# A change to a kernel

A Trainium2 kernel in raw Bass for eight cores. Each change is traced through the code before it is run; then its result is given, and at the end why.

## The inputs

From the reference program:

~~~python
kernel_name = 'mk_recurrent_d1_jaxref_1024_a8fac0'
~~~

The reference program's inputs, by name, type and shape, before any split over the cores:

~~~text
L0_attn_hidden_states: float32 [16, 2048, 1024]
L0_attn_x0_mu: float32 [1024]
L0_attn_x0_w: float32 [160, 1024]
L0_attn_x2_w: float32 [1024, 160]
L0_attn_x_bias: float32 [5, 1024]
L0_attn_r_w: float32 [512, 1024]
L0_attn_w_w1: float32 [64, 1024]
L0_attn_w_w2: float32 [512, 64]
L0_attn_w_b2: float32 [512]
L0_attn_k_w: float32 [512, 1024]
L0_attn_v_w: float32 [1024, 1024]
L0_attn_g_w: float32 [1024, 1024]
L0_attn_bonus: float32 [4, 128]
L0_attn_gn_w: float32 [1024]
L0_attn_gn_b: float32 [1024]
L0_attn_o_w: float32 [1024, 1024]
L0_ffn_w_gate: int32 [3072, 1024]
L0_ffn_w_up: int32 [3072, 1024]
L0_ffn_w_down: int32 [1024, 3072]
~~~

## The kernel

This version passes the check below. Parts that the changes do not touch are left out, as marked.

~~~python
import numpy as np
import concourse.bass as bass
import concourse.mybir as mybir
from concourse.bass_utils import run_bass_kernel_spmd
F32 = mybir.dt.float32
BF16 = mybir.dt.bfloat16
I32 = mybir.dt.int32
U8 = mybir.dt.uint8
AF = mybir.ActivationFunctionType
ALU = mybir.AluOpType
AX = mybir.AxisListType
B, L, D = 16, 2048, 1024
NCORES = 8
SPC = B // NCORES
T = 512
NMT = L // T
NST = T // 128
TH = T // 2
NC = D // 128
KD, VD, NH, DK, DV, CH = 512, 1024, 4, 128, 256, 32
GLR, LR, HHID = 64, 32, 3072
NHC = HHID // 128
EPS = 1e-5
INV127 = 1.0 / 127.0
NCH = T // CH
W33 = NCH * 33
def host_consts():
    t = np.arange(128)
    sel = np.tile((t[:, None] < t[None, :]).astype(np.uint8), (1, NH))
    ident = np.zeros((128, 64), np.int32)
    ident[t, t // 2] = np.where(t % 2, 0x3F800000, 0x3F80)
    return {"c_ident": ident, "c_sel": sel}
IR, IW, IK, IV, IG = 0, 1, 2, 3, 4
# ... lines 34 to 36 left out
    def lhsT_tiles(w):
        o, i = w.shape
        return np.ascontiguousarray(w.T.reshape(i // 128, 128, o).transpose(1, 0, 2))
    def halves(w):
        return np.stack([lhsT_tiles(w[0:512]), lhsT_tiles(w[512:1024])])
# ... lines 42 to 74 left out
WSHAPES = {
# ... lines 76 to 86 left out
N_MT = SPC * NMT
LAST = N_MT - 1
NGU = 6
NWD = 5
RING = ["r", "k", "v0", "v1", "g0", "g1", "o0", "o1"]
LAST_CAST_GU = [3 if h < 4 else 2 + (h + h // 4) % 4 for h in range(NHC)]
LAST_CAST_RING = [3, 3, 3, 3, 4, 4, 1, 1]
LAST_CAST = 5
XB0 = 4
MIX_POS = {IW: 0, IR: 1, IK: 2, IV: 3, IG: 4}
XIN_SLOT = {IW: 0, IR: 1, IK: 0, IV: 1, IG: 0}
def tally(uses):
    casts = plain = kept = 0
    for i, last in uses:
        if i <= last:
            casts += 1
            kept += i == last
        else:
            plain += 1
    return casts, plain, kept
def gu_counts(it, hc):
    return tally([(i, LAST_CAST_GU[h]) for i in range(it + 1)
                  for h in range(hc % NGU, NHC, NGU) if (i, h) <= (it, hc)])
def ring_counts(it, j):
    return tally([(i, LAST_CAST_RING[h]) for i in range(it + 1)
                  for h in range(j % 4, 8, 4) if (i, h) <= (it, j)])
def wd_index(it, half, g):
    return 8 * it + 4 * half + g
def wd_counts(n):
    uses = range(n % NWD, n + 1, NWD)
    return sum(m < 8 for m in uses), sum(m >= 8 for m in uses)
def by_dma(it):
    return it >= XB0
def xn_pe(n):
    return min(n, 4 * (XB0 + 1))
def xn_dma(n):
    return n - xn_pe(n)
def og_pe(n):
    return min(n, 4 * XB0) + max(0, n - (4 * LAST + 2))
def og_dma(n):
    return n - og_pe(n)
def build_program():
    nc = bass.Bass("TRN2", target_bir_lowering=False,
                   dynamic_dma_scratch_size=4096)
    x_d = nc.dram_tensor("x", [SPC, L, D], F32, kind="ExternalInput").ap()
    out_d = nc.dram_tensor("out", [SPC, L, D], F32, kind="ExternalOutput").ap()
    wdr = {n: nc.dram_tensor(n, shp, dt, kind="ExternalInput").ap()
           for n, (shp, dt) in WSHAPES.items()}
    kept_gu = nc.dram_tensor("kept_gu", [NHC, 128, 2, NC, 128], BF16).ap()
    kept_ring = nc.dram_tensor("kept_ring", [8, 128, NC, 512], BF16).ap()
    kept_wd = nc.dram_tensor("kept_wd", [2, 4, 128, 6, 512], BF16).ap()
    ring_src = [wdr["w_r"], wdr["w_k"], wdr["w_v"][0], wdr["w_v"][1],
                wdr["w_g"][0], wdr["w_g"][1], wdr["w_o"][0], wdr["w_o"][1]]
    A = nc.alloc_sbuf_tensor
    sb_ring = A("sb_ring", [128, 4, NC, 512], BF16)
    sb_wx0 = A("sb_wx0", [128, NC, 160], BF16)
    sb_wxw = A("sb_wxw", [128, NC, 2, LR], BF16)
# ... lines 144 to 152 left out
    sb_sel = A("sb_sel", [128, NH * 128], U8)
    sb_wd = A("sb_wd", [128, NWD, 6, 512], BF16)
    sb_gu = A("sb_gu", [128, NGU, 2, NC, 128], BF16)
    sb_hall = A("sb_hall", [128, NHC, T], BF16)
    sb_xnT = A("sb_xnT", [128, NC, T], BF16)
# ... lines 158 to 218 left out
    PB = [nc.alloc_psum_tensor("PB%d" % i, [128, 512], F32) for i in range(8)]
    GB = [PB[0], PB[2]]
    UB = [PB[1], PB[3]]
    PM = PB[4:8]
    P_mt = PB[2]
    P_tr = PB[3][:].bitcast(BF16)
    P_first = [PB[2][:].bitcast(BF16), P_tr]
    P_o = [PB[4], PB[5]]
    P_w = [PB[6], PB[7]]
    P_og = PB[6][:].bitcast(BF16)
    sems = {}
    def S(name):
        if name not in sems:
            sems[name] = nc.alloc_semaphore(name)
        return sems[name]
    (d_id, d_cst, d_x0w, d_x2w, d_w2c, d_gn) = (
        S("d_" + n) for n in ("id", "cst", "x0w", "x2w", "w2c", "gn"))
    d_x = [S("d_x0"), S("d_x1")]
    d_res = [S("d_res%d" % t) for t in range(NST)]
    d_out = [S("d_out%d" % t) for t in range(NST)]
    d_gu = [S("d_gu%d" % i) for i in range(NGU)]
    d_ring = [S("d_ring%d" % i) for i in range(4)]
    d_wd = [S("d_wd%d" % i) for i in range(NWD)]
    l_gu = [S("l_gu%d" % i) for i in range(NGU)]
    l_ring = [S("l_ring%d" % i) for i in range(4)]
    l_wd = [S("l_wd%d" % i) for i in range(NWD)]
    k_gu = [S("k_gu%d" % i) for i in range(NGU)]
    k_ring = [S("k_ring%d" % i) for i in range(4)]
    k_wd = [S("k_wd%d" % i) for i in range(8)]
    (a_stat, a_x5, a_silu, a_h1, a_q, a_k, a_we, a_exE, a_exI, a_exS, a_dd,
     a_v, a_g, a_D, a_ksT, a_ogT) = (S("a_" + n) for n in (
         "stat", "x5", "silu", "h1", "q", "k", "we", "exE", "exI", "exS", "dd",
         "v", "g", "D", "ksT", "ogT"))
    (v_init, v_xnt, v_xnT, v_xin0, v_mx, v_xin, v_h, v_qk, v_dg, v_scan, v_suf,
     v_fac, v_S, v_o, v_sel, v_bn, v_og, v_sg, v_out) = (
         S("v_" + n) for n in (
             "init", "xnt", "xnT", "xin0", "mx", "xin", "h", "qk", "dg", "scan",
             "suf", "fac", "S", "o", "sel", "bn", "og", "sg", "out"))
    (t_xn, t_gu, t_x0, t_mx, t_w1, t_r, t_k, t_w2, t_dg, t_v, t_g, t_mt, t_ks,
     t_o, t_ow, t_wd, t_D, t_og, t_O) = (S("t_" + n) for n in (
         "xn", "gu", "x0", "mx", "w1", "r", "k", "w2", "dg", "v", "g", "mt",
         "ks", "o", "ow", "wd", "D", "og", "O"))
    p_ln, p_gn, p_mean, p_msq, p_var, p_ve = (
        S("p_" + n) for n in ("ln", "gn", "mean", "msq", "var", "ve"))
    d_rep = {n: S("d_rep%d" % n) for n in (IR, IK, IV, IG)}
    d_xp = [S("d_xp0"), S("d_xp1")]
    d_xt, d_og = [S("d_xt0"), S("d_xt1")], [S("d_og0"), S("d_og1")]
    p_init, v_lbn = S("p_init"), S("v_lbn")
    d_sel, v_ones, t_gnb, a_gnb, a_wx = (S("d_sel"), S("v_ones"), S("t_gnb"), S("a_gnb"), S("a_wx"))
    with nc.Block() as pre:
        first_x = d_x + d_xp
        all_sems = [s_ for s_ in sems.values() if s_ not in first_x + [d_id]]
        n_sp = len(all_sems) // 10
        @pre.sync
        def _(e):
            for j in range(NST):
                e.sem_clear(first_x[j])
                e.dma_start(x_first[j], x_d[0, j * 128:(j + 1) * 128, :]
                            ).then_inc(first_x[j], 16)
            for s_ in all_sems[:n_sp]:
                e.sem_clear(s_)
        @pre.gpsimd
        def _(e):
            for s_ in all_sems[n_sp::4]:
                e.sem_clear(s_)
        @pre.scalar
        def _(e):
            e.sem_clear(d_id)
            e.dma_start(sb_id[:].bitcast(I32), wdr["c_ident"]).then_inc(d_id, 16)
            for s_ in all_sems[n_sp + 1::4]:
                e.sem_clear(s_)
        @pre.vector
        def _(e):
            for s_ in all_sems[n_sp + 2::4]:
                e.sem_clear(s_)
        @pre.tensor
        def _(e):
            for s_ in all_sems[n_sp + 3::4]:
                e.sem_clear(s_)
    def tok(it, t):
        s, m = divmod(it, NMT)
        return s, slice(m * T + t * 128, m * T + (t + 1) * 128)
    def og_by_dma(it, t):
        return by_dma(it) and not (it == LAST and t >= 2)
    def ogT(it, t):
        if og_by_dma(it, t) and t % 2:
            return sb_q[:].rearrange("p h t -> p (h t)")[:, 0:1024].rearrange(
                "p (c t) -> p c t", c=NC)
        return sb_ogT[:]
    def wait_dma_pairs(e, pair, count):
        for p in range(2):
            if (count + 1 - p) // 2:
                e.wait_ge(pair[p], 16 * ((count + 1 - p) // 2))
    def wait_xn_blocks(e, n):
        wait_dma_pairs(e, d_xt, xn_dma(n))
        if not xn_dma(n):
            e.wait_ge(v_xnT, n)
    def wait_og_blocks(e, n):
        wait_dma_pairs(e, d_og, og_dma(n))
        e.wait_ge(a_ogT, og_pe(n))
    def out_banks(it, t):
        return PB[2:4] if it == LAST and t == 2 else P_o
    def d_unit(u):
        return (u % 4, u // 4)
    def wait_down_done(e, n):
        k, g = divmod(n, 4)
        if g < 3:
            e.wait_ge(t_wd, 3 * k + g + 1)
        else:
            e.wait_ge(t_D, 4 * k + 4)
    def sync_program(e):
        def load_x(it, j):
            n = 4 * it + j
            s, ts = tok(it, j)
            if j < 2:
                e.wait_ge(t_v, 8 * it)
            else:
                e.wait_ge(v_xnt, n - 1)
            e.dma_start(x_ln[j % 2], x_d[s, ts, :]).then_inc(d_x[j % 2], 16)
        def load_res(it, t):
            s, ts = tok(it, t)
            if t < 2:
                e.wait_ge(t_g, 8 * (it + 1))
            else:
                e.wait_ge(t_D, 8 * it + 5)
            e.dma_start(res[t], x_d[s, ts, :]).then_inc(d_res[t], 16)
        def store_out(it, t):
            s, ts = tok(it, t)
            e.wait_ge(v_out, 4 * it + t + 1)
            if it == LAST and t == 3:
                e.dma_start(out_d[s, ts, 0:512], res[t][:, 0:512]
                            ).then_inc(d_out[t], 16)
                e.wait_ge(v_out, 4 * it + t + 2)
                e.dma_start(out_d[s, ts, 512:1024], res[t][:, 512:1024]
                            ).then_inc(d_out[t], 16)
                return
            e.dma_start(out_d[s, ts, :], res[t]).then_inc(d_out[t], 16)
        def replicate_x5(it, n):
            if n == IG:
                e.wait_ge(t_mx, 10 * it + 2 * MIX_POS[IR] + 2)
            else:
                e.wait_ge(a_x5, it + 1)
            for j in range(4):
                e.dma_start(x5_rep[n][32 * j:32 * j + 32, :], x5_src[n]
                            ).then_inc(d_rep[n], 16)
        def keep_gu(it, hc):
            if it != LAST_CAST_GU[hc]:
                return
            e.wait_ge(d_gu[hc % NGU], 16 * gu_counts(it, hc)[0])
            e.dma_start(kept_gu[hc], sb_gu[:, hc % NGU]
                        ).then_inc(k_gu[hc % NGU], 16)
        def keep_ring(it, j):
            if it != LAST_CAST_RING[j]:
                return
            e.wait_ge(d_ring[j % 4], 32 * ring_counts(it, j)[0])
            e.dma_start(kept_ring[j], sb_ring[:, j % 4]
                        ).then_inc(k_ring[j % 4], 16)
        def keep_wd(it, half, g):
            if it:
                return
            n = wd_index(it, half, g)
            e.wait_ge(d_wd[n % NWD], 32 * wd_counts(n)[0])
            e.dma_start(kept_wd[half, g], sb_wd[:, n % NWD]
                        ).then_inc(k_wd[n], 16)
        def transpose_xn(it, j):
            n = 4 * it + j
            e.wait_ge(v_xnt, n + 1)
            if j == 0:
                e.wait_ge(t_gu, NHC * it)
                e.wait_ge(v_xin, 5 * it)
            e.dma_start_transpose(sb_xnT[:, :, 128 * j:128 * j + 128],
                                  xnt[j % 2]).then_inc(d_xt[j % 2], 16)
        def transpose_og(it, t):
            if not og_by_dma(it, t):
                return
            e.wait_ge(v_og, 4 * it + t + 1)
            if t % 2:
                e.wait_ge(t_mt, 4 * it + 4)
                e.wait_ge(t_O, 4 * it + t - 1)
            else:
                e.wait_ge(t_O, 4 * it + max(t - 1, 0))
            e.dma_start_transpose(ogT(it, t), sb_gate[:, t, :]
                                  ).then_inc(d_og[t % 2], 16)
        def late_loop(it):
            nxt = it + 1 < N_MT
            if nxt:
                load_x(it + 1, 2)
                transpose_xn(it + 1, 0)
            load_res(it, 0)
            load_res(it, 1)
            if nxt:
                load_x(it + 1, 3)
                transpose_xn(it + 1, 1)
            transpose_og(it, 0)
            if nxt:
                transpose_xn(it + 1, 2)
            transpose_og(it, 1)
            if nxt:
                transpose_xn(it + 1, 3)
            load_res(it, 2)
            load_res(it, 3)
            store_out(it, 0)
            transpose_og(it, 2)
            store_out(it, 1)
            transpose_og(it, 3)
            if nxt:
                for hc in range(4):
                    keep_gu(it + 1, hc)
                keep_ring(it + 1, 0)
                keep_ring(it + 1, 1)
            store_out(it, 2)
            store_out(it, 3)
        e.dma_start(sb_sel[:], wdr["c_sel"]).then_inc(d_sel, 16)
        for it in range(N_MT):
            nxt = it + 1 < N_MT
            keep_gu(it, 4)
            keep_gu(it, 5)
            replicate_x5(it, IR)
            replicate_x5(it, IK)
            replicate_x5(it, IV)
            if it == 1:
                for g in range(4):
                    keep_wd(0, 1, g)
            for hc in range(6, 9):
                keep_gu(it, hc)
            replicate_x5(it, IG)
            keep_gu(it, 9)
            keep_ring(it, 2)
            for hc in range(10, 13):
                keep_gu(it, hc)
            keep_ring(it, 3)
            for hc in range(13, 17):
                keep_gu(it, hc)
            keep_ring(it, 4)
            for hc in range(17, 22):
                keep_gu(it, hc)
            if nxt:
                load_x(it + 1, 0)
                load_x(it + 1, 1)
            keep_ring(it, 5)
            keep_gu(it, 22)
            keep_gu(it, 23)
            if by_dma(it):
                late_loop(it)
                continue
            if nxt:
                load_x(it + 1, 2)
            load_res(it, 0)
            load_res(it, 1)
            for g in range(4):
                keep_wd(it, 0, g)
            if nxt:
                load_x(it + 1, 3)
            keep_ring(it, 6)
            keep_ring(it, 7)
            if nxt:
                for hc in range(4):
                    keep_gu(it + 1, hc)
            load_res(it, 2)
            load_res(it, 3)
            store_out(it, 0)
            store_out(it, 1)
            if nxt:
                keep_ring(it + 1, 0)
                keep_ring(it + 1, 1)
            store_out(it, 2)
            store_out(it, 3)
        for t in range(NST):
            e.wait_ge(d_out[t], 16 * (N_MT + t // 3))
    def pool_program(e):
        def cast_gu(it, hc):
            if it > LAST_CAST_GU[hc]:
                return
            n = it * NHC + hc
            sl = hc % NGU
            if n >= NGU:
                e.wait_ge(t_gu, n - NGU + 1)
                kept = gu_counts(*divmod(n - NGU, NHC))[2]
                if kept:
                    e.wait_ge(k_gu[sl], 16 * kept)
            e.dma_start(sb_gu[:, sl], wdr["w_gu"][hc],
                        max_dma_last_dim=8192).then_inc(d_gu[sl], 16)
        def cast_ring(it, j, p):
            if it > LAST_CAST_RING[j]:
                return
            sl = j % 4
            if p:
                e.dma_start(sb_ring[:, sl, 4:8], ring_src[j][:, 4:8],
                            max_dma_last_dim=8192).then_inc(d_ring[sl], 16)
                return
            if j < 2 and it:
                e.wait_ge(t_g, 8 * it - 4 + 4 * j)
            elif j < 4 and it:
                e.wait_ge(t_O, 4 * it)
            elif j == 4:
                e.wait_ge(t_r, it + 1)
            elif j == 5:
                e.wait_ge(t_k, it + 1)
            elif j >= 6:
                e.wait_ge(t_v, 8 * it + 4 * (j - 5))
            kept = ring_counts(it, j)[2] - (it == LAST_CAST_RING[j])
            if kept:
                e.wait_ge(k_ring[sl], 16 * kept)
            e.dma_start(sb_ring[:, sl, 0:4], ring_src[j][:, 0:4],
                        max_dma_last_dim=8192).then_inc(d_ring[sl], 16)
        def cast_wd(it, half, g, p):
            if it:
                return
            c0 = 6 * g + 3 * p
            n = wd_index(it, half, g)
            if n >= NWD and p == 0:
                wait_down_done(e, n - NWD)
                e.wait_ge(k_wd[n - NWD], 16)
            e.dma_start(sb_wd[:, n % NWD, 3 * p:3 * p + 3, :],
                        wdr["w_fd"][half, :, c0:c0 + 3, :],
                        max_dma_last_dim=8192).then_inc(d_wd[n % NWD], 16)
        def ln_rstd(it, j):
            n = 4 * it + j
            st = sb_ls[:, j, :]
            lr = sb_lr[:, j, :]
            if it == 0:
                e.wait_ge(v_lbn, j + 1)
                e.tensor_scalar(out=lr[:, 3:4], in0=lr[:, 1:2], scalar1=EPS,
                                scalar2=None, op0=ALU.add).then_inc(p_var, 1)
                e.wait_ge(p_var, n + 1)
                e.tensor_tensor(out=lr[:, 4:5], in0=lr[:, 3:4],
                                in1=sb_mh[:, 0:1], op=ALU.pow).then_inc(p_ln, 1)
                return
            stats = n - 3
            e.wait_ge(a_stat, stats)
            e.wait_ge(v_xnt, n - 3)
            e.tensor_scalar(out=lr[:, 0:1], in0=st[:, 0:1], scalar1=1.0 / D,
                            scalar2=None, op0=ALU.mult)
            e.tensor_scalar(out=lr[:, 1:2], in0=st[:, 1:2], scalar1=1.0 / D,
                            scalar2=EPS, op0=ALU.mult, op1=ALU.add
                            ).then_inc(p_mean, 1)
            e.wait_ge(p_mean, stats)
            e.tensor_tensor(out=lr[:, 2:3], in0=lr[:, 0:1], in1=lr[:, 0:1],
                            op=ALU.mult).then_inc(p_msq, 1)
            e.wait_ge(p_msq, stats)
            e.tensor_tensor(out=lr[:, 3:4], in0=lr[:, 1:2], in1=lr[:, 2:3],
                            op=ALU.subtract).then_inc(p_var, 1)
            e.wait_ge(p_var, n + 1)
            e.tensor_tensor(out=lr[:, 4:5], in0=lr[:, 3:4], in1=sb_mh[:, 0:1],
                            op=ALU.pow).then_inc(p_ln, 1)
        def gn_rstd(it, t):
            n = 4 * it + t
            e.wait_ge(v_bn, n + 1)
            if n:
                e.wait_ge(v_og, n)
            e.tensor_scalar(out=sb_ve[:], in0=sb_mv[:, :, 1], scalar1=EPS,
                            scalar2=None, op0=ALU.add).then_inc(p_ve, 1)
            e.wait_ge(p_ve, n + 1)
            e.tensor_tensor(out=sb_rs[:], in0=sb_ve[:], in1=sb_mh[:],
                            op=ALU.pow).then_inc(p_gn, 1)
        e.memset(sb_mh[:], -0.5).then_inc(p_init, 1)
        cast_gu(0, 0)
        cast_gu(0, 1)
        ln_rstd(0, 0)
        e.dma_start(sb_wx0[:], wdr["w_x0"]).then_inc(d_x0w, 16)
        ln_rstd(0, 1)
        e.dma_start(gn_rows, wdr["w_gn"]).then_inc(d_gn, 16)
        ln_rstd(0, 2)
        cast_gu(0, 2)
        ln_rstd(0, 3)
        e.dma_start(sb_wx2[:], wdr["w_x2"]).then_inc(d_x2w, 16)
        e.dma_start(sb_ww1[:], wdr["w_w1"]).then_inc(d_x2w, 16)
        cast_gu(0, 3)
        cast_ring(0, 0, 0)
        cast_ring(0, 0, 1)
        cast_gu(0, 4)
        cast_gu(0, 5)
        e.dma_start(sb_ww2[:], wdr["w_w2"]).then_inc(d_w2c, 16)
        e.dma_start(sb_u[:], wdr["w_u"]).then_inc(d_w2c, 16)
        cast_gu(0, 6)
        cast_gu(0, 7)
        cast_gu(0, 8)
        cast_ring(0, 1, 0)
        cast_gu(0, 9)
        cast_gu(0, 10)
        cast_ring(0, 1, 1)
        cast_gu(0, 11)
        cast_gu(0, 12)
        cast_ring(0, 2, 0)
        cast_gu(0, 13)
        cast_ring(0, 2, 1)
        cast_gu(0, 14)
        cast_ring(0, 3, 0)
        cast_gu(0, 15)
        cast_ring(0, 3, 1)
        cast_gu(0, 16)
        cast_ring(0, 4, 0)
        cast_gu(0, 17)
        cast_gu(0, 18)
        cast_ring(0, 4, 1)
        cast_gu(0, 19)
        cast_wd(0, 0, 0, 0)
        cast_gu(0, 20)
        cast_ring(0, 5, 0)
        cast_gu(0, 21)
        cast_gu(0, 22)
        cast_ring(0, 5, 1)
        cast_gu(0, 23)
        cast_wd(0, 0, 0, 1)
        for g in range(1, 4):
            cast_wd(0, 0, g, 0)
            cast_wd(0, 0, g, 1)
        for it in range(N_MT):
            nxt = it + 1 < N_MT
            if it:
                for hc in range(4 if it == 1 else NGU, 8):
                    cast_gu(it, hc)
                for j in range(2, 6):
                    for p in range(2):
                        cast_ring(it, j, p)
                        cast_gu(it, 4 * j + 2 * p)
                        cast_gu(it, 4 * j + 2 * p + 1)
            else:
                for j in (6, 7):
                    cast_ring(0, j, 0)
                    cast_ring(0, j, 1)
                cast_wd(0, 1, 0, 0)
                cast_wd(0, 1, 0, 1)
            if it == 1:
                for j in (6, 7):
                    cast_ring(1, j, 0)
                    cast_ring(1, j, 1)
            if nxt:
                ln_rstd(it + 1, 0)
                if it:
                    for hc in range(NGU):
                        cast_gu(it + 1, hc)
            for t in range(NST):
                if nxt and t < 3:
                    ln_rstd(it + 1, t + 1)
                gn_rstd(it, t)
                if t == 1:
                    for g in range(1, 4):
                        cast_wd(it, 1, g, 0)
                        cast_wd(it, 1, g, 1)
                if t == 2 and it == 0:
                    for hc in range(4):
                        cast_gu(1, hc)
                if t == 2 and nxt:
                    for j in (0, 1):
                        cast_ring(it + 1, j, 0)
                        cast_ring(it + 1, j, 1)
    def scalar_program(e):
        def load_gu(it, hc):
            if it >= N_MT or it <= LAST_CAST_GU[hc]:
                return
            sl = hc % NGU
            kept = gu_counts(it, hc)[2]
            if it <= LAST_CAST + 1:
                e.wait_ge(k_gu[sl], 16 * kept)
            e.dma_start(sb_gu[:, sl], kept_gu[hc]).then_inc(l_gu[sl], 16)
        def load_ring(it, j):
            if it >= N_MT or it <= LAST_CAST_RING[j]:
                return
            sl = j % 4
            kept = ring_counts(it, j)[2]
            if it <= LAST_CAST + 1:
                e.wait_ge(k_ring[sl], 16 * kept)
            e.dma_start(sb_ring[:, sl], kept_ring[j]).then_inc(l_ring[sl], 16)
        def load_wd(it, half, g):
            if it == 0:
                return
            n = wd_index(it, half, g)
            wait_down_done(e, n - NWD)
            if it == 1:
                e.wait_ge(k_wd[n - 8], 16)
                if n - NWD < 8:
                    e.wait_ge(k_wd[n - NWD], 16)
            e.dma_start(sb_wd[:, n % NWD], kept_wd[half, g]
                        ).then_inc(l_wd[n % NWD], 16)
        def ln_stat(it, j):
            n = 4 * it + j
            src = x_ln[j % 2]
            e.wait_ge(d_x[j % 2], 16 * (n // 2))
            e.wait_ge(p_ln, n - 3)
            e.wait_ge(v_h, NHC * it)
            e.drain()
            e.activation(out=junk, in_=src, func=AF.Copy,
                         bias=0.0, scale=1.0, accum_out=sb_ls[:, j, 0:1])
            e.drain()
            e.activation(out=junk, in_=src, func=AF.Square,
                         accum_out=sb_ls[:, j, 1:2]).then_inc(a_stat, 1)
        def silu_gu(it, hc):
            p = hc % 2
            n = it * NHC + hc
            e.wait_ge(t_gu, n + 1)
            if n >= 2:
                e.wait_ge(v_h, n - 1)
            e.activation(out=sb_scr[:, p, :], in_=GB[p][:], func=AF.Silu,
                         bias=0.0, scale=INV127).then_inc(a_silu, 1)
            load_gu(*divmod(n + NGU, NHC))
        def silu_down(it, u):
            t, half = d_unit(u)
            e.wait_ge(t_D, 8 * it + u + 1)
            if u == 0 and it:
                e.wait_ge(v_sg, 4 * it)
            e.activation(out=gff[:, t * D + half * 512:t * D + half * 512 + 512],
                         in_=PB[u % 2][:], func=AF.Silu, bias=0.0, scale=INV127
                         ).then_inc(a_D, 1)
        def copy_ksT(it, t):
            e.wait_ge(t_ks, 4 * it + t + 1)
            e.activation(out=sb_ksT[:].rearrange("p h t -> p (h t)"),
                         in_=P_tr[:, 0:512], func=AF.Copy, bias=0.0, scale=1.0
                         ).then_inc(a_ksT, 1)
        def copy_ogT(it, t):
            n = 4 * it + t
            if og_by_dma(it, t):
                return
            e.wait_ge(t_og, og_pe(n + 1))
            if n:
                e.wait_ge(t_O, n)
            e.activation(out=sb_ogT[:].rearrange("p c t -> p (c t)"), in_=P_og,
                         func=AF.Copy, bias=0.0, scale=1.0).then_inc(a_ogT, 1)
# ... lines 737 to 775 left out
        def copy_gn(k):
            dst = (sb_gnw, sb_gnb)[k // 2][:]
            e.wait_ge(t_gnb, k + 1)
            e.activation(out=dst[:, 512 * (k % 2):512 * (k % 2) + 512],
                         in_=PM[k % 2][:], func=AF.Copy, bias=0.0, scale=1.0
                         ).then_inc(a_gnb, 1)
# ... lines 782 to 792 left out
        for it in range(N_MT):
# ... lines 794 to 856 left out
            for half in range(2):
                if half == 1:
                    copy_ksT(it, 0)
                for t in range(NST):
                    e.wait_ge(t_g, 8 * it + 4 * half + t + 1)
                    e.activation(out=sb_gate[:, t, half * 512:half * 512 + 512],
                                 in_=PM[t][:], func=AF.Silu).then_inc(a_g, 1)
                load_ring(it + 1, half)
            for t in range(NST):
# ... lines 866 to 868 left out
                if t < 3:
                    copy_ksT(it, t + 1)
                elif not nxt:
                    copy_ogT(it, 2)
                    copy_ogT(it, 3)
                if t == 1:
# ... lines 875 to 877 left out
                    load_wd(it, 1, 3)
                elif t == 2:
                    copy_ogT(it, 1)
                silu_down(it, 2 * t + 1)
# ... lines 882 to 886 left out
    def vector_program(e):
        def make_h(it, hc):
            p = hc % 2
            n = it * NHC + hc
            e.wait_ge(a_silu, n + 1)
            if hc == 0 and it:
                e.wait_ge(t_D, 8 * it)
            e.scalar_tensor_tensor(out=sb_hall[:, hc, :], in0=UB[p][:],
                                   scalar=INV127, in1=sb_scr[:, p, :],
                                   op0=ALU.mult, op1=ALU.mult).then_inc(v_h, 1)
        def ln_xnt(it, j):
            n = 4 * it + j
            e.wait_ge(p_ln, n + 1)
            if n >= 2:
                wait_dma_pairs(e, d_xt, xn_dma(n - 1))
                if not xn_dma(n - 1):
                    e.wait_ge(t_xn, n - 1)
            e.tensor_scalar(out=xnt[j % 2],
                            in0=x_ln[j % 2] if it else x_first[j],
                            scalar1=sb_lr[:, j, 0:1], op0=ALU.subtract,
                            scalar2=sb_lr[:, j, 4:5], op1=ALU.mult
                            ).then_inc(v_xnt, 1)
        def copy_xnT(it, j):
            n = 4 * it + j
            e.wait_ge(t_xn, n + 1)
            if j == 0 and it:
                e.wait_ge(t_gu, NHC * it)
            e.tensor_copy(out=sb_xnT[:, :, j * 128:(j + 1) * 128],
                          in_=P_tr.rearrange("p (c t) -> p c t", c=NC)
                          ).then_inc(v_xnT, 1)
        def shift_and_xin0(it):
# ... lines 918 to 922 left out
            if it == 0:
                e.wait_ge(d_cst, 32)
                e.wait_ge(v_xnT, 4)
            elif by_dma(it - 1):
                wait_xn_blocks(e, 4 * (it + 1))
            e.drain()
# ... lines 929 to 941 left out
        def mix_half(it, n, half):
# ... lines 943 to 945 left out
            if half == 0:
                if n == IW:
                    if it:
                        e.wait_ge(t_g, 8 * it)
                        e.wait_ge(d_out[0], 16 * it)
                        e.wait_ge(d_out[1], 16 * it)
                elif n == IR:
                    e.wait_ge(t_x0, it + 1)
                elif n == IK:
                    e.wait_ge(t_w1, it + 1)
                elif n == IV:
                    e.wait_ge(t_r, it + 1)
                else:
                    e.wait_ge(t_k, it + 1)
            for j in range(4):
# ... lines 961 to 965 left out
        def mix_sum(it, n):
            p = XIN_SLOT[n]
            e.drain()
            e.tensor_tensor(out=sb_xin[:, p], in0=sb_xin[:, p], in1=sb_xnT[:],
                            op=ALU.add).then_inc(v_xin, 1)
        def bcast(g):
            return g.unsqueeze(2).broadcast_to([128, NH * NCH, CH])
        def chunks(x):
            return x[:].rearrange("p h (c j) -> p (h c) j", j=CH)
        def flat(x):
            return x[:].rearrange("p h t -> p (h t)")
        def qk_product(it):
            e.wait_ge(a_q, 4 * it + 4)
            e.wait_ge(a_k, 4 * it + 4)
            if it:
                e.wait_ge(t_mt, 4 * it)
            e.tensor_tensor(out=flat(sb_x64), in0=flat(sb_q), in1=flat(sb_k),
                            op=ALU.mult).then_inc(v_qk, 1)
        def clear_pads(it):
            e.wait_ge(d_rep[IG], 64 * (it + 1))
            e.memset(sb_wc[:, :, :, 0:1], 0.0)
            e.memset(smask, 1.0)
            e.drain()
            e.memset(smask.rearrange("p (c j) -> p c j", j=33)[:, :, 0:1], 0.0)
        def copy_diag(it):
            e.wait_ge(t_dg, it + 1)
            e.tensor_copy(out=sb_diag[:], in_=PM[3][:, 0:16]).then_inc(v_dg, 1)
# ... lines 993 to 1037 left out
            def half_blocks(x, half):
                return x[:].rearrange("p h (b f j) -> p (h b) f j", f=2, j=64
                                      )[:, :, half, :].rearrange(
                                          "p b (c j) -> p b c j", j=CH)
# ... lines 1042 to 1054 left out
        def select_scores(it, t):
            e.wait_ge(t_mt, 4 * it + t + 1)
            if it == 0 and t == 0:
                e.wait_ge(d_sel, 16)
            e.copy_predicated(out=sb_mt[:].rearrange("p h t -> p (h t)"),
                              mask=sb_sel[:], data=P_mt[:]).then_inc(v_sel, 1)
        def update_state(it, t):
            e.wait_ge(t_ow, 4 * it + t + 1)
            for h in range(NH):
                e.scalar_tensor_tensor(
                    out=sb_S[:, h, :], in0=sb_S[:, h, :],
                    scalar=sb_GS[:, 4 * h + t:4 * h + t + 1],
                    in1=P_w[h // 2][:, 256 * (h % 2):256 * (h % 2) + 256],
                    op0=ALU.mult, op1=ALU.add)
            e.drain()
            e.tensor_copy(out=sb_Sb[:].rearrange("p h v -> p (h v)"),
                          in_=sb_S[:].rearrange("p h v -> p (h v)")
                          ).then_inc(v_S, 1)
        def evac_o(it, t):
            for h in range(NH):
                if h % 2 == 0:
                    e.wait_ge(t_o, 8 * it + 2 * t + h // 2 + 1)
                i = e.scalar_tensor_tensor(
                    out=o_sb[:, 256 * h:256 * h + 256],
                    in0=sb_v[:, t, 256 * h:256 * h + 256],
                    scalar=sb_diag[:, 4 * t + h:4 * t + h + 1],
                    in1=P_o[h // 2][:, 256 * (h % 2):256 * (h % 2) + 256],
                    op0=ALU.mult, op1=ALU.add)
                if h % 2:
                    i.then_inc(v_o, 1)
        def group_stats(it, t):
            e.drain()
            for h in range(NH):
                e.bn_stats(out=sb_bs[:, h, :], in_=o_sb[:, 256 * h:256 * h + 256])
            e.drain()
            for h in range(NH):
                i = e.bn_aggr(out=sb_mv[:, h, :], in_=sb_bs[:, h, :])
            i.then_inc(v_bn, 1)
# ... lines 1093 to 1144 left out
        def first_stat(j):
            e.wait_ge(d_x[j] if j < 2 else d_xp[j - 2], 16)
            e.bn_stats(out=sb_bs[:, 2 * (j % 2), :], in_=x_first[j][:, 0:512])
            e.bn_stats(out=sb_bs[:, 2 * (j % 2) + 1, :],
                       in_=x_first[j][:, 512:1024])
            e.drain()
            e.bn_aggr(out=sb_lr[:, j, 0:2],
                      in_=sb_bs[:, 2 * (j % 2):2 * (j % 2) + 2, :].rearrange(
                          "p a b -> p (a b)")).then_inc(v_lbn, 1)
# ... lines 1154 to 1172 left out
        for it in range(N_MT):
# ... lines 1174 to 1217 left out
            for t in range(NST):
                evac_o(it, t)
                update_state(it, t)
                if nxt and not by_dma(it):
                    copy_xnT(it + 1, t)
                group_stats(it, t)
# ... lines 1224 to 1237 left out
    def tensor_program(e):
        def warm(k):
            for _ in range(k):
                e.matmul(PM[0][:, 0:128], sb_id[:], sb_id[:], start=True,
                         stop=True)
        def xn_transpose(it, j):
            n = 4 * it + j
            e.wait_ge(v_xnt, n + 1)
            if it:
                e.wait_ge(a_ksT, 4 * (it - 1) + j + 1)
            elif j >= 2:
                e.wait_ge(v_xnT, n - 1)
            dst = P_tr if it else P_first[j % 2]
            for c in range(NC):
                i = e.transpose(dst[:, c * 128:(c + 1) * 128],
                                xnt[j % 2][:, c * 128:(c + 1) * 128], sb_id[:])
            i.then_inc(t_xn, 1)
        def gate_up(it, hc):
            p = hc % 2
            n = it * NHC + hc
            sl = n % NGU
            casts, plain, _ = gu_counts(it, hc)
            if it <= LAST_CAST_GU[hc]:
                e.wait_ge(d_gu[sl], 16 * casts)
            else:
                e.wait_ge(l_gu[sl], 16 * plain)
            if hc < 2:
                wait_xn_blocks(e, 4 * (it + 1))
                if it:
                    e.wait_ge(a_D, 8 * it - 1)
                    e.wait_ge(v_sel, 4 * it)
            else:
                e.wait_ge(v_h, n - 1)
            for c in range(NC):
                e.matmul(GB[p][:], sb_gu[:, sl, 0, c, :], sb_xnT[:, c, :],
                         start=(c == 0), stop=(c == NC - 1))
            if hc == 0 and it:
                e.wait_ge(a_D, 8 * it)
            for c in range(NC):
                i = e.matmul(UB[p][:], sb_gu[:, sl, 1, c, :], sb_xnT[:, c, :],
                             start=(c == 0), stop=(c == NC - 1))
            i.then_inc(t_gu, 1)
        def wait_ring(it, j):
            casts, plain, _ = ring_counts(it, j)
            if it <= LAST_CAST_RING[j]:
                e.wait_ge(d_ring[j % 4], 32 * casts)
            else:
                e.wait_ge(l_ring[j % 4], 16 * plain)
        def wait_wd(it, half, g):
            n = wd_index(it, half, g)
            casts, plain = wd_counts(n)
            if it == 0:
                e.wait_ge(d_wd[n % NWD], 32 * casts)
            else:
                e.wait_ge(l_wd[n % NWD], 16 * plain)
        def wd_slot(it, half, g):
            return sb_wd[:, wd_index(it, half, g) % NWD]
        def mix_round(it, n, half):
            if half:
                e.wait_ge(v_mx, 40 * it + 8 * MIX_POS[n] + 4)
            elif n != IW:
                e.wait_ge(d_rep[n], 64 * (it + 1))
            for j in range(4):
                if n == IW:
                    x5 = sb_x5[32 * j:32 * j + 32, 1, :]
                else:
                    x5 = x5_rep[n][32 * j:32 * j + 32, :]
                i = e.matmul(PM[j][:], sb_wx2[32 * j:32 * j + 32, n, half, :],
                             x5, start=True, stop=True,
                             tile_position=(32 * j, 0))
            i.then_inc(t_mx, 1)
        def wait_xin(it, n):
            e.wait_ge(v_xin, 5 * it + MIX_POS[n] + 1)
        def scores(it, t):
            if t == 0:
                e.wait_ge(v_fac, it + 1)
                e.wait_ge(v_h, NHC * (it + 1))
            else:
                e.wait_ge(v_sel, 4 * it + t)
            b = 128 * t
            for h in range(NH):
                o0 = 128 * h
# ... lines 1320 to 1341 left out
        def ks_transpose(it, t):
            if t == 0:
                e.wait_ge(v_h, NHC * (it + 1))
            elif it + 1 < N_MT and not by_dma(it):
                e.wait_ge(v_xnT, 4 * (it + 1) + t)
            else:
                e.wait_ge(a_ksT, 4 * it + t)
            for h in range(NH):
                i = e.transpose(P_tr[:, h * 128:(h + 1) * 128],
                                sb_ks[:, h, 128 * t:128 * t + 128], sb_id[:])
            i.then_inc(t_ks, 1)
# ... lines 1353 to 1395 left out
        def down_second(it, u):
            t, half = d_unit(u)
            for hc in range(12, NHC):
                if hc % 6 == 0 and t == 0:
                    wait_wd(it, half, hc // 6)
                i = e.matmul(PB[u % 2][:], sb_hall[:, hc, 128 * t:128 * t + 128],
                             wd_slot(it, half, hc // 6)[:, hc % 6, :],
                             start=False, stop=(hc == NHC - 1),
                             skip_group_check=True)
                if t == 3 and hc == 17:
                    i.then_inc(t_wd, 1)
            i.then_inc(t_D, 1)
        def og_transpose(it, t):
            if og_by_dma(it, t):
                return
            s = min(t + 1, 3)
            e.wait_ge(v_og, 4 * it + t + 1)
            e.wait_ge(v_S, 4 * it + s + 1)
            if t == 3 or (it == LAST and t == 2):
                e.wait_ge(a_ogT, og_pe(4 * it + t))
            for c in range(NC):
                i = e.transpose(P_og[:, c * 128:(c + 1) * 128],
                                sb_gate[:, t, c * 128:(c + 1) * 128], sb_id[:])
            i.then_inc(t_og, 1)
        def out_proj(it, t):
            po = out_banks(it, t)
            wait_og_blocks(e, 4 * it + t + 1)
            if it == LAST and t == 2:
                e.wait_ge(a_ksT, 4 * it + 4)
                e.wait_ge(v_sel, 4 * it + 4)
            elif it == LAST and t == 3:
                e.wait_ge(v_sg, 4 * it + 2)
            elif t >= 2:
                e.wait_ge(v_sg, 4 * it + t)
            for half in range(2):
                wait_ring(it, 6 + half)
                e.wait_ge(v_o, 8 * it + 2 * min(t + 2, 3) + half + 1)
                for c in range(NC):
                    i = e.matmul(po[half][:], ogT(it, t)[:, c, :],
                                 sb_ring[:, 2 + half, c, :], start=(c == 0),
                                 stop=(c == NC - 1), skip_group_check=True)
                if it == LAST and t == 3 and half == 0:
# ... lines 1438 to 1444 left out
        def spread_gn(k):
            if k:
                e.wait_ge(a_gnb, k)
            for j in range(2):
                e.matmul(PM[j][:], gn_ones, gn_rows[:, k + j, :], start=True,
                         stop=True).then_inc(t_gnb, 1)
# ... lines 1451 to 1456 left out
        for it in range(N_MT):
            nxt = it + 1 < N_MT
            e.wait_ge(v_xin0, it + 1)
            if it == 0:
                e.wait_ge(d_x0w, 16)
                e.wait_ge(a_wx, 1)
            else:
                e.wait_ge(a_ogT, og_pe(4 * it))
                e.wait_ge(v_S, 4 * it)
# ... lines 1466 to 1479 left out
            if it == 0:
                e.wait_ge(d_x2w, 32)
            else:
                e.wait_ge(v_sg, 4 * it)
            mix_round(it, IW, 0)
# ... lines 1485 to 1506 left out
            for kt in range(4):
                for c in range(NC):
                    i = e.matmul(PM[kt][:],
                                 sb_ring[:, 0, c, kt * 128:(kt + 1) * 128],
                                 sb_xin[:, 1, c, :], start=(c == 0),
                                 stop=(c == NC - 1))
# ... lines 1513 to 1522 left out
            for kt in range(4):
                for c in range(NC):
                    i = e.matmul(PM[kt][:],
                                 sb_ring[:, 1, c, kt * 128:(kt + 1) * 128],
                                 sb_xin[:, 0, c, :], start=(c == 0),
                                 stop=(c == NC - 1))
# ... lines 1529 to 1555 left out
            for half in range(2):
                wait_ring(it, 2 + half)
                for t in range(NST):
                    if half == 0:
                        e.wait_ge(a_we, 4 * it + t + 1)
                    else:
                        e.wait_ge(a_v, 8 * it + t + 1)
                    for c in range(NC):
                        i = e.matmul(PM[t][:],
                                     sb_xin[:, 1, c, 128 * t:128 * t + 128],
                                     sb_ring[:, 2 + half, c, :], start=(c == 0),
                                     stop=(c == NC - 1))
                    i.then_inc(t_v, 1)
# ... lines 1569 to 1577 left out
            for half in range(2):
# ... lines 1579 to 1582 left out
                for t in range(NST):
                    if half == 1:
                        e.wait_ge(a_g, 8 * it + t + 1)
                    for c in range(NC):
                        i = e.matmul(PM[t][:],
                                     sb_xin[:, 0, c, 128 * t:128 * t + 128],
                                     sb_ring[:, half, c, :], start=(c == 0),
                                     stop=(c == NC - 1))
                    i.then_inc(t_g, 1)
            for t in range(NST):
                out_and_kv(it, t)
                if nxt and not by_dma(it):
                    xn_transpose(it + 1, t)
                if t < 3:
# ... lines 1597 to 1601 left out
                if t < 3:
                    ks_transpose(it, t + 1)
                if t == 3 and not nxt:
                    og_transpose(it, 2)
                down_first(it, 2 * t + 1)
                if t in (1, 2):
                    og_transpose(it, t - 1)
                if t == 3 and not nxt:
                    out_proj(it, 2)
                    og_transpose(it, 3)
# ... lines 1612 to 1626 left out
def kernel(**inputs):
# ... lines 1628 to 1632 left out
    for nm, (shp, dt) in WSHAPES.items():
        src = wts[nm] if nm in wts else cons[nm]
        base[nm] = np.ascontiguousarray(src)
    in_maps = []
# ... lines 1637 to 1644 left out
~~~

## The check

Each version is built for the chip and then run in the instruction-level simulator with its race detector on. The run must end, and the outputs must be finite and agree with the reference within bounds. A version can fail by a data race, a semaphore race, a deadlock, NaN or inf, wrong values, a read of memory that it has not written, or a refusal by the build. The simulator fills memory that was never written with NaN and refuses most reads of bytes that still belong to an earlier tile.

## Change 1, to the kernel above

~~~diff
--- before.py
+++ after.py
@@ -112,9 +112,10 @@
                   for h in range(j % 4, 8, 4) if (i, h) <= (it, j)])
 def wd_index(it, half, g):
     return 8 * it + 4 * half + g
+IN_RING = (5, 6)
 def wd_counts(n):
-    uses = range(n % NWD, n + 1, NWD)
-    return sum(m < 8 for m in uses), sum(m >= 8 for m in uses)
+    uses = [m for m in range(n % NWD, n + 1, NWD) if m not in IN_RING]
+    return sum(m < 12 for m in uses), sum(m >= 12 for m in uses)
 def by_dma(it):
     return it >= XB0
 def xn_pe(n):
@@ -244,7 +245,7 @@
     l_wd = [S("l_wd%d" % i) for i in range(NWD)]
     k_gu = [S("k_gu%d" % i) for i in range(NGU)]
     k_ring = [S("k_ring%d" % i) for i in range(4)]
-    k_wd = [S("k_wd%d" % i) for i in range(8)]
+    k_wd = [S("k_wd%d" % i) for i in range(12)]
     (a_stat, a_x5, a_silu, a_h1, a_q, a_k, a_we, a_exE, a_exI, a_exS, a_dd,
      a_v, a_g, a_D, a_ksT, a_ogT) = (S("a_" + n) for n in (
          "stat", "x5", "silu", "h1", "q", "k", "we", "exE", "exI", "exS", "dd",
@@ -263,6 +264,7 @@
     d_rep = {n: S("d_rep%d" % n) for n in (IR, IK, IV, IG)}
     d_xp = [S("d_xp0"), S("d_xp1")]
     d_xt, d_og = [S("d_xt0"), S("d_xt1")], [S("d_og0"), S("d_og1")]
+    d_wx = [S("d_wx0"), S("d_wx1")]
     p_init, v_lbn = S("p_init"), S("v_lbn")
     d_sel, v_ones, t_gnb, a_gnb, a_wx = (S("d_sel"), S("v_ones"), S("t_gnb"), S("a_gnb"), S("a_wx"))
     with nc.Block() as pre:
@@ -320,6 +322,15 @@
         return PB[2:4] if it == LAST and t == 2 else P_o
     def d_unit(u):
         return (u % 4, u // 4)
+    def wd_place(n):
+        if n in IN_RING:
+            return sb_ring[:, n - 5, 0:6, :]
+        return sb_wd[:, n % NWD]
+    def wait_wd_cast(e, n):
+        if n in IN_RING:
+            e.wait_ge(d_wx[n - 5], 32)
+        else:
+            e.wait_ge(d_wd[n % NWD], 32 * wd_counts(n)[0])
     def wait_down_done(e, n):
         k, g = divmod(n, 4)
         if g < 3:
@@ -373,12 +384,9 @@
             e.wait_ge(d_ring[j % 4], 32 * ring_counts(it, j)[0])
             e.dma_start(kept_ring[j], sb_ring[:, j % 4]
                         ).then_inc(k_ring[j % 4], 16)
-        def keep_wd(it, half, g):
-            if it:
-                return
-            n = wd_index(it, half, g)
-            e.wait_ge(d_wd[n % NWD], 32 * wd_counts(n)[0])
-            e.dma_start(kept_wd[half, g], sb_wd[:, n % NWD]
+        def keep_wd(n):
+            wait_wd_cast(e, n)
+            e.dma_start(kept_wd[n // 4 % 2, n % 4], wd_place(n)
                         ).then_inc(k_wd[n], 16)
         def transpose_xn(it, j):
             n = 4 * it + j
@@ -437,8 +445,8 @@
             replicate_x5(it, IK)
             replicate_x5(it, IV)
             if it == 1:
-                for g in range(4):
-                    keep_wd(0, 1, g)
+                keep_wd(4)
+                keep_wd(7)
             for hc in range(6, 9):
                 keep_gu(it, hc)
             replicate_x5(it, IG)
@@ -465,8 +473,9 @@
                 load_x(it + 1, 2)
             load_res(it, 0)
             load_res(it, 1)
-            for g in range(4):
-                keep_wd(it, 0, g)
+            if it == 1:
+                for n in range(8, 12):
+                    keep_wd(n)
             if nxt:
                 load_x(it + 1, 3)
             keep_ring(it, 6)
@@ -476,6 +485,9 @@
                     keep_gu(it + 1, hc)
             load_res(it, 2)
             load_res(it, 3)
+            if it == 0:
+                keep_wd(5)
+                keep_wd(6)
             store_out(it, 0)
             store_out(it, 1)
             if nxt:
@@ -506,7 +518,10 @@
                 e.dma_start(sb_ring[:, sl, 4:8], ring_src[j][:, 4:8],
                             max_dma_last_dim=8192).then_inc(d_ring[sl], 16)
                 return
-            if j < 2 and it:
+            if j < 2 and it == 1:
+                wait_down_done(e, 5 + j)
+                e.wait_ge(k_wd[5 + j], 16)
+            elif j < 2 and it:
                 e.wait_ge(t_g, 8 * it - 4 + 4 * j)
             elif j < 4 and it:
                 e.wait_ge(t_O, 4 * it)
@@ -522,16 +537,21 @@
             e.dma_start(sb_ring[:, sl, 0:4], ring_src[j][:, 0:4],
                         max_dma_last_dim=8192).then_inc(d_ring[sl], 16)
         def cast_wd(it, half, g, p):
-            if it:
-                return
             c0 = 6 * g + 3 * p
             n = wd_index(it, half, g)
-            if n >= NWD and p == 0:
-                wait_down_done(e, n - NWD)
-                e.wait_ge(k_wd[n - NWD], 16)
-            e.dma_start(sb_wd[:, n % NWD, 3 * p:3 * p + 3, :],
+            if n in IN_RING:
+                if p == 0:
+                    e.wait_ge(t_g, 4 * (n - 4))
+                sem = d_wx[n - 5]
+            else:
+                if n >= NWD and p == 0:
+                    wait_down_done(e, {10: 0, 11: 1}.get(n, n - NWD))
+                    if n == 9:
+                        e.wait_ge(k_wd[4], 16)
+                sem = d_wd[n % NWD]
+            e.dma_start(wd_place(n)[:, 3 * p:3 * p + 3, :],
                         wdr["w_fd"][half, :, c0:c0 + 3, :],
-                        max_dma_last_dim=8192).then_inc(d_wd[n % NWD], 16)
+                        max_dma_last_dim=8192).then_inc(sem, 16)
         def ln_rstd(it, j):
             n = 4 * it + j
             st = sb_ls[:, j, :]
@@ -584,10 +604,10 @@
         e.dma_start(sb_wx2[:], wdr["w_x2"]).then_inc(d_x2w, 16)
         e.dma_start(sb_ww1[:], wdr["w_w1"]).then_inc(d_x2w, 16)
         cast_gu(0, 3)
+        cast_gu(0, 4)
+        cast_gu(0, 5)
         cast_ring(0, 0, 0)
         cast_ring(0, 0, 1)
-        cast_gu(0, 4)
-        cast_gu(0, 5)
         e.dma_start(sb_ww2[:], wdr["w_w2"]).then_inc(d_w2c, 16)
         e.dma_start(sb_u[:], wdr["w_u"]).then_inc(d_w2c, 16)
         cast_gu(0, 6)
@@ -626,7 +646,13 @@
         for it in range(N_MT):
             nxt = it + 1 < N_MT
             if it:
-                for hc in range(4 if it == 1 else NGU, 8):
+                if it == 1:
+                    cast_gu(1, 4)
+                    cast_gu(1, 5)
+                    for j in (0, 1):
+                        cast_ring(1, j, 0)
+                        cast_ring(1, j, 1)
+                for hc in range(NGU, 8):
                     cast_gu(it, hc)
                 for j in range(2, 6):
                     for p in range(2):
@@ -637,9 +663,13 @@
                 for j in (6, 7):
                     cast_ring(0, j, 0)
                     cast_ring(0, j, 1)
-                cast_wd(0, 1, 0, 0)
-                cast_wd(0, 1, 0, 1)
+                for g in range(2):
+                    cast_wd(0, 1, g, 0)
+                    cast_wd(0, 1, g, 1)
             if it == 1:
+                for g in range(4):
+                    cast_wd(1, 0, g, 0)
+                    cast_wd(1, 0, g, 1)
                 for j in (6, 7):
                     cast_ring(1, j, 0)
                     cast_ring(1, j, 1)
@@ -648,18 +678,20 @@
                 if it:
                     for hc in range(NGU):
                         cast_gu(it + 1, hc)
+                else:
+                    cast_wd(0, 1, 2, 0)
+                    cast_wd(0, 1, 2, 1)
             for t in range(NST):
                 if nxt and t < 3:
                     ln_rstd(it + 1, t + 1)
                 gn_rstd(it, t)
                 if t == 1:
-                    for g in range(1, 4):
-                        cast_wd(it, 1, g, 0)
-                        cast_wd(it, 1, g, 1)
+                    cast_wd(it, 1, 3, 0)
+                    cast_wd(it, 1, 3, 1)
                 if t == 2 and it == 0:
                     for hc in range(4):
                         cast_gu(1, hc)
-                if t == 2 and nxt:
+                if t == 2 and nxt and it:
                     for j in (0, 1):
                         cast_ring(it + 1, j, 0)
                         cast_ring(it + 1, j, 1)
@@ -681,13 +713,13 @@
                 e.wait_ge(k_ring[sl], 16 * kept)
             e.dma_start(sb_ring[:, sl], kept_ring[j]).then_inc(l_ring[sl], 16)
         def load_wd(it, half, g):
-            if it == 0:
+            n = wd_index(it, half, g)
+            if n < 12:
                 return
-            n = wd_index(it, half, g)
             wait_down_done(e, n - NWD)
-            if it == 1:
+            if n < 20:
                 e.wait_ge(k_wd[n - 8], 16)
-                if n - NWD < 8:
+                if n - NWD < 12:
                     e.wait_ge(k_wd[n - NWD], 16)
             e.dma_start(sb_wd[:, n % NWD], kept_wd[half, g]
                         ).then_inc(l_wd[n % NWD], 16)
@@ -1286,12 +1318,12 @@
         def wait_wd(it, half, g):
             n = wd_index(it, half, g)
             casts, plain = wd_counts(n)
-            if it == 0:
-                e.wait_ge(d_wd[n % NWD], 32 * casts)
+            if n < 12:
+                wait_wd_cast(e, n)
             else:
                 e.wait_ge(l_wd[n % NWD], 16 * plain)
         def wd_slot(it, half, g):
-            return sb_wd[:, wd_index(it, half, g) % NWD]
+            return wd_place(wd_index(it, half, g))
         def mix_round(it, n, half):
             if half:
                 e.wait_ge(v_mx, 40 * it + 8 * MIX_POS[n] + 4)
~~~

### Trace

1. The diff, in order.
   - `IN_RING = (5, 6)` and `wd_counts`: 5 and 6 leave the slot counts, and the cast/load border moves from n=8 to n=12.
   - `k_wd` grows from 8 to 12; `d_wx` adds two semaphores.
   - `wd_place` and `wait_wd_cast`: uses 5 and 6 live in `sb_ring` slots 0 and 1, chunks 0:6; the others in `sb_wd` slot n%5.
   - SP: `keep_wd(n)` now for 4, 7 (it=1, early), 8..11 (it=1, later), 5, 6 (it=0); 0..3 are no longer kept.
   - Pool `cast_ring`: (1,0) and (1,1) get new waits.
   - Pool `cast_wd`: the `if it: return` goes; new targets and waits.
   - Pool order: `cast_gu(0,4)`/`(0,5)` earlier, ring casts of it=1 later, casts for n=8..11 added, n=4..7 rearranged.
   - Act `load_wd`: starts at n=12.
   - PE `wait_wd`, `wd_slot`: follow the new places.

2. Slot arithmetic. `sb_wd` slot 0 holds 0, 10, 15, 20; slot 1 holds 1, 11, 16; slot 2 holds 2, 7, 12; slot 3 holds 3, 8, 13; slot 4 holds 4, 9, 14. For n=10, `range(0, 11, 5)` gives 0, 5, 10; without 5, two casts, so PE waits d_wd[0]>=64. For n=15 the plain count is 1, so l_wd[0]>=16. Both agree with the casts and loads intended.

3. New semaphores. `d_wx` is made before `all_sems` is listed, so both are cleared in the first block. Counting the printed names gives about 147 in all, under the 256 on the core, of which some are reserved.

4. Do casts 5 and 6 overwrite live ring weights? Slot 0 holds j=4 and slot 1 holds j=5, the two halves of the gate. `e.wait_ge(t_g, 4 * (n - 4))` gives t_g>=4 for n=5 and t_g>=8 for n=6, the last reads of halves 0 and 1. PE reads them after d_wx[n-5]>=32, two DMAs of 16 each. Closed.

5. When does the ring take its slots back? `cast_ring(1,0,0)` waits `wait_down_done(e, 5)`: k=1, g=1, so t_wd>=5, and k_wd[5]>=16. `cast_ring(1,1,0)` waits t_wd>=6 and k_wd[6]. Their p=1 halves are issued behind those waits on the same sequencer. SP issues `keep_wd(5)` and `keep_wd(6)` after load_res waits for t_D>=5, none of which needs the it=1 ring. PE reaches t_wd=6 in unit 7 of it=0. No cycle; closed.

6. Casts 7..11. n=7 waits down_done(2), t_wd>=3. n=8 waits down_done(3), t_D>=4. n=9 waits t_wd>=4 and k_wd[4], because slot 4 held 4. n=10 and n=11 wait for uses 0 and 1 through the dictionary. Uses 0, 1, 2, 3 have no store, so no store can be overtaken. SP issues `keep_wd(4)` after the three replications of it=1, ahead of anything that needs n=9. Closed.

7. Kept copies. `kept_wd[1, 0..3]` comes from 4, 5, 6, 7 and `kept_wd[0, 0..3]` from 8..11. Loads 12..19 wait k_wd[n-8], thus 4..11 in turn; loads 12..16 also wait k_wd[n-5], thus 7..11, for the slot they overwrite. Some of the Act call sites are left out, so their exact positions stay open; nothing printed shows a cycle.

8. With `if it: return` gone from `cast_wd`, which calls run with it>=1? The wanted ones sit under `if it == 1:`, with half 0. `cast_wd(0, 1, ...)` passes a literal 0. The remaining one is in the t loop of every it:
   `if t == 1:` / `cast_wd(it, 1, 3, 0)` / `cast_wd(it, 1, 3, 1)`.
   Its only condition is t==1. For it=0 it is n=7, as meant. For it=1 it is n = 8+4+3 = 15; for it=2, n=23; for the last it=7, n=63.

9. Following n=15 on Pool. 15 is not in `IN_RING`; `n >= NWD and p == 0` holds; the dictionary has no 15, so the wait is down_done(10): k=2, g=2, t_wd>=9. The k_wd wait is only for n==9. Then two DMAs write `sb_wd[:, 0, 0:3]` and `[:, 0, 3:6]` and increment d_wd[0], taking it from 64 to 96 and on.

10. Who else touches slot 0 then? Act prints `load_wd(it, 1, 3)` in its t==1 branch. For it=1 that is n=15 too: it waits down_done(10), k_wd[7] and k_wd[10], and then writes `sb_wd[:, 0]` from `kept_wd[1, 3]`, incrementing l_wd[0]. Is either write ordered behind the other? Pool waits for no l_wd, and Act for no d_wd. They go through two issuing engines, and the Trainium skill's DMA page states that nothing orders DMAs across the 16 engines except a wait on the completion semaphore. So two writes of the same bytes are unordered.

11. Does PE close it? For n=15, `wait_wd` takes the `else` arm and waits l_wd[0]>=16 only. d_wd[0] is awaited by PE for n<12 only, so the Pool DMAs may write slot 0 while units 4..7 of it=1 read it. Load 20 goes into slot 0 after down_done(15), an `sb_wd` write with half 0 weights.

12. Does SP's store of slot 0 add another conflict? `keep_wd(10)` reads `sb_wd[:, 0]`; the Pool cast of n=15 waits for use 10 on PE but not for k_wd[10]. That read and the write are unordered too.

13. Could d_wd[0] make this a semaphore fault first? PE has seen 64 before t_wd reaches 9, so the additional increments arrive after the value that `keep_wd(10)` asks for is already complete. The wait cannot be satisfied early by them. The memory conflict stands ahead of this.

14. Could a hang come before it? The Pool wait at it=1 is t_wd>=9, reached in unit 3, and the Pool position (after `gn_rstd(1,1)`) is the one from which it=0 waits t_wd>=3. PE gets to that unit without a later Pool instruction by the same token as in it=0. Steps 5 and 6 found no cycle before.

15. Would the values show it? At it=1 both writers carry the same half 1, group 3 weights, so finite and probably even equal numbers can result. The detector judges ordering and not equality.

16. Forecast. The ring parking and its bookkeeping close. The unguarded `cast_wd(it, 1, 3, p)` runs from it=1 on and writes an `sb_wd` slot that Act loads, PE reads and SP stores, with no wait joining them. That lack of order holds on every schedule, so a data race on `sb_wd` is expected first; a hang in unseen Act positions is only possible.

Verdict before the run: it fails with a data race (chance of passing: 4 in 100).

### Result

The version failed with a data race.

~~~text
RaceCondition: Single-core race (core 0)
WRITE(sb_wd) without proper synchronization with prior op WRITE(sb_wd) that updates l_wd0 to 16, but this WRITE only waited on l_wd0 >= 0. Both are SDMA packets (numbered per (queue, engine) ring, over the whole run, in the order their producers registered them): prior is packets on HWDGE queue of Activation (qActDynamicHW) engines 0,1,2,3,4,5,6,7,8,9,10,11,12,13,14,15 (#6 on engine 0); current is packets on SWDGE queue 0 (qPoolDynamic) engines 0,1,2,3,4,5,6,7,8,9,10,11,12,13,14,15 (#116 on engine 0): different DMA queues, and nothing but a waited semaphore orders packets across queues. Remedy [cut]
Prior Instruction I-2052 : ACT DMACopy out=[dt.bfloat16@sb_wd_set:[[15360, 128], [1, 3072]]] in=[dt.bfloat16@kept_wd_set+2752512:[[3072, 128], [1, 3072]]] queue=qActDynamicHW mode=Copy oob_is_err=True cce_op=AluOpType.bypass single_packet=False ant_dge_precooked=True  update:S[l_wd0]+=16
Current Instruction I-1040 :  PL DMACopy out=[dt.bfloat16@sb_wd_set:[[15360, 128], [1, 1536]]] in=[dt.int32@w_fd_set+1582080:[[12288, 128], [1, 1536]]] queue=qPoolDynamic mode=Copy oob_is_err=True cce_op=AluOpType.bypass single_packet=False ant_dge_precooked=False  update:S[d_wd0]+=16
~~~

## Trying a fix

Steps 8 to 10 found it: I-2052 is Act's `load_wd(1, 1, 3)`, n=15, slot 0, l_wd0 to 16; I-1040 is Pool's unguarded `cast_wd(it, 1, 3, 0)`. Its w_fd offset gives half 1, chunk 18. The remedy text is cut. Repair: run that cast pair at it=0 only.

~~~diff
--- before.py
+++ after.py
@@ -686,5 +686,5 @@
                     ln_rstd(it + 1, t + 1)
                 gn_rstd(it, t)
-                if t == 1:
+                if t == 1 and it == 0:
                     cast_wd(it, 1, 3, 0)
                     cast_wd(it, 1, 3, 1)
~~~

Every printed `cast_wd` call then has n below 12, and Act alone fills slots from n=12. d_wd[0] ends at 64 and d_wd[3] at 64, as `wd_counts` expects. The guard adds no wait, so it adds no cycle. The remaining risk is a fault hidden so far: new k_wd waits at left-out Act positions, or the ring slots lent to uses 5 and 6. Their printed waits cover store and last read. Chance of passing: 91 in 100.

The patched version passed the check.

The run confirms that `t == 1 and it == 0` removes the fault, and that the k_wd waits in left-out Act positions and the lent ring slots, feared in the forecast, brought no failure in the simulator; the patched version was not run on a chip. The patch cures it without adding a wait. It gives up only casts that repeated Act's loads; no other printed call needs the guard.

## Why change 1 failed

The rule that decides the case comes from the message and the Trainium skill's DMA page: only a waited completion semaphore orders DMAs of different queues. Before the change, `if it:` followed by `return` in `cast_wd` protected these calls.

A chip could be harmed too. Both writers carry equal weights, but an unordered Pool write may also overtake the store `keep_wd(10)`. No run shown here exhibits that damage.

The trace in hindsight. The forecast was right; steps 8 to 10 decided it.

Step 11 is false in "an `sb_wd` write with half 0 weights": n=20 is 8×2+4, so half 1, group 0.

Steps 7 and 14 rest partly on left-out Act and PE lines. The failing run already shows that Act's load 15 was issued, so its waits, k_wd[10] among them, had been met. The patched version passed, so no hang lay in the waits that it keeps.

Step 12's second conflict, with the store of `keep_wd(10)`, was not reported; the patched version lacks it, since Pool no longer casts n=15.

To carry over. When an early return is removed from a helper so that it serves one more iteration, list every call site with its loop values and check that each unwanted trip is still stopped, by a guard at the call or by a narrower one in the helper. Here one pair of calls under `t == 1` still ran for every `it`.
